# A change to a kernel

A Trainium2 kernel in raw Bass. Each change is traced through the code before it is run; then its result is given, and at the end why.

## The inputs

From the reference program:

~~~python
kernel_name = 'mk_macaron_d1_jaxref_r8_c6a4de'
~~~

The reference program's inputs, by name, type and shape:

~~~text
L0_attn_x: float32 [8, 1024, 128]
L0_attn_Wq: float32 [128, 128]
L0_attn_Wk: float32 [128, 128]
L0_attn_Wv: float32 [128, 128]
L0_attn_Wo: float32 [128, 128]
L0_attn_bo: float32 [128]
L0_ffn_Wg: float32 [8, 128, 512]
L0_ffn_Wu: float32 [8, 128, 512]
L0_ffn_Wd: float32 [8, 512, 128]
~~~

## The kernel

This version passes the check below. Parts that the changes do not touch are left out, as marked.

~~~python
from collections import defaultdict
from contextlib import ExitStack
import concourse.bass as bass
from concourse import mybir
P = 128
F32 = mybir.dt.float32
F16 = mybir.dt.float16
I32 = mybir.dt.int32
ALU = mybir.AluOpType
ACT = mybir.ActivationFunctionType
AX = mybir.AxisListType
LN_EPS = 1e-5
ATT_EPS = 1e-5
HEADS = 16
W_EXP = 4
MIN_EXP = 40
H_EXP = 2 * (7 + W_EXP + 1) - 15
# ... lines 18 to 24 stand in the diff
SPARE = 680
def macaron_program(nc, x_d, wq_d, wk_d, wv_d, wo_d, bo_d, wg_d, wu_d, wd_d, out_d):
    B, L, E = x_d.shape
    X, _, FF = wg_d.shape
    D = E // HEADS
    T = 512
    TT = T // P
    BB = L // T
    NB = B * BB
    SL = FF // P
    NC = X * SL
# ... lines 36 to 50 left out
    seg_of = {fb: s for s, fb in enumerate(segs)}
    NS = len(segs)
    NU = NS * NC
    assert B == 8 and len(seg_of) == 2 * NB
    pe_at, act_at, dve_at, pool_at, sp_at = (defaultdict(list) for _ in range(5))
    load, pair, held = defaultdict(int), {}, {}
# ... lines 57 to 66 left out
    def vector(t, kind, i, n, two=False):
        while True:
            share = room(t, n)
            if share and not (two and any(pair.get(u) == "pool" for u in share)):
                break
            t += 1
        for u, part in share.items():
            load[u] += part
            if two:
                pair[u] = "dve"
        dve_at[t].append((kind, i))
        end = max(share)
        return end + (SPARE - load[end] < 192)
    def gpsimd(t, kind, i, units):
        while any(t + k in pair for k in range(units)):
            t += 1
        pair.update({t + k: "pool" for k in range(units)})
        pool_at[t].append((kind, i))
        return t + units
    def take(t, kind, i, then=None):
        while t in held or t + 1 in held or (then and room(t + 1, T + 64) is None):
            t += 1
        held[t] = held[t + 1] = (kind, i)
        pe_at[t].append((kind, i))
        if then:
            vector(t + 1, then, i, T + 64)
        return t
    normed = {"": 0, "att_": 0}
    def layer_norm(t, i, of):
        t = vector(t, of + "stats", i, SPARE)
        t = vector(t, of + "aggr", i, SPARE // 2)
        pool_at[t].append((of + "rstd", i))
        t = max(t + 2, normed[of])
        for j in range(TT):
            act_at[t + j].append((of + "norm", TT * i + j))
        act_at[t + TT].append((of + "hi", i))
        t = gpsimd(t + TT + 1, of + "lo", i, 1)
# ... lines 104 to 110 stand in the diff
        return t + 6
    load.update({t: -(T + 64) for t in range(NC)})
    for x in range(X):
        for w, lead in (("g", -6), ("u", -5), ("d", 0)):
            t = LATE.get((w, x), max(SL * x + lead, 0))
            if x or w == "d":
                act_at[t].append(("w" + w + "_hi", x))
# ... lines 118 to 122 left out
    for t, kind, i in MAXIMA:
# ... lines 124 to 130 left out
    for s, (f, blk) in enumerate(segs):
        if s:
            layer_norm(NC * s - NORM_LEAD, s, "")
        if s == 0:
            results(NU_A + LAG + 1, 0)
# ... lines 136 to 141 stand in the diff
    t = NC
# ... lines 143 to 157 stand in the diff
            act_at[t + 1].append(("q_evac", a))
            t = take(t + 3, "proj_v", a)
            act_at[t + 1].append(("v_evac", a))
        t += 2
        while (any((t + k - LAG) % NC == 0 for k in range(-4, 8))
               or any(load[t + k] for k in range(1, 4)) or any(act_at[t + k] for k in range(-2, 4))
# ... lines 164 to 171 left out
        sp_at[t].append(("store_k", b))
        for a in blocks_of(b):
            t = vector(t, "phi_q", a, T + 64, True)
        sp_at[t].append(("store_q", b))
        begin = t
        for a in blocks_of(b):
            t = vector(t, "z_scan", a, 2 * T + 64, True)
            z = gpsimd(t, "q_z", a, 1)
        return begin, z
    def att_rounds(b, stored, t, before, rounds):
        begin = v = max(stored + 2, rounds)
        sp_at[t].append(("den_store", b))
        t = max(t + 3, before)
        sp_at[t].append(("den_load", b))
        t = vector(t + 6, "den", b, L + 64)
        act_at[t].append(("den_eps", b))
        recip = vector(t + 1, "recip", b, 7 * P)
        sp_at[recip].append(("rden_store", b))
        sp_at[recip + 2].append(("rden_load", b))
        recip += 6
        v = gpsimd(v, "k_v", b * D, 2)
        sp_at[max(v - 6, stored)] += [("k_rep", b * D), ("q_rep", b * D)]
        for r in range(b * D, (b + 1) * D):
            for j in range(BB):
                v = vector(v, "kv_scan", BB * r + j, 2 * T + 64, True)
            if (r + 1) % D:
                v = gpsimd(v, "q_state", r, 3)
                pool_at[v - 3].append(("k_v", r + 1))
                if r % D:
                    pool_at[v - 3].append(("num_add", r))
                sp_at[max(v - 9, stored)] += [("k_rep", r + 1), ("q_rep", r + 1)]
            else:
                v = gpsimd(v, "q_state", r, 2)
        pool_at[v + 1].append(("num_add", r))
# ... lines 206 to 214 stand in the diff
        if b < B:
            heads.append(att_head(b, NC + LAG + 4 + ATT_STEP * b))
        if b:
            ends = att_rounds(b - 1, *heads[b - 1], *ends)
    FIRST, LAST = -1, NU + LAG + 8
    owed = defaultdict(int)
    for t in exp_at:
        owed.update({t + k: n for k, n in OWED.items()})
    down_in, made = defaultdict(list), 0
    for t in range(LAG, LAST):
        while made < min(NU, t - LAG + 1 - owed[t]) and not (t == made + LAG and (made % NC == 0 or made == NU_A)):
            down_in[t].append(made)
# ... lines 227 to 237 stand in the diff
        wg_hi, wg_lo = sb("wg_hi", [P, NC * P], F16), sb("wg_lo", [P, NC * P], F16)
        wu_hi, wu_lo = sb("wu_hi", [P, NC * P], F16), sb("wu_lo", [P, NC * P], F16)
        wd_hi, wd_lo = sb("wd_hi", [P, NC * P], F16), sb("wd_lo", [P, NC * P], F16)
        x_tok = sb("x_tok", [P, NB * TT, E])
        n_raw = NC * P
        NR = 3
        names = [("k_act", L), ("k_lin", L), ("q_act", L), ("q_lin", L), ("v_T", 2 * L), ("rden", L), ("num", L),
                 ("k_rep", NR * L), ("q_rep", NR * L), ("kv", NR * L)]
        arena = sb("arena", [P, max(3 * n_raw, sum(n for _, n in names))])
        raw_g, raw_u, raw_d = (arena[:, i * n_raw:(i + 1) * n_raw] for i in range(3))
        part, at = {}, 0
        for name, n in names:
            part[name] = arena[:, at:at + n]
# ... lines 251 to 256 stand in the diff
        def h_sb(n):
            return arena[:, 3 * n_raw + n % NHF * T:3 * n_raw + (n % NHF + 1) * T]
        silu_sb = sb("silu_sb", [P, 3, T])
        NH = 8
        h_hi, h_lo = sb("h_hi", [P, NH, T], F16), sb("h_lo", [P, NH, T], F16)
        down_sb, turn_sb = sb("down_sb", [P, T]), sb("turn_sb", [P, T])
        Q32 = 32
# ... lines 264 to 268 left out
        stats = sb("stats", [P, 4, TT, 6])
        mean_var = sb("mean_var", [P, 4, TT, 2])
        var_eps, rstd = sb("var_eps", [P, 4, TT]), sb("rstd", [P, 4, TT])
        shift = sb("shift", [P, 4, TT])
        minus_half = sb("minus_half", [P, TT])
        ident, ones = sb("ident", [P, P]), sb("ones", [P, P])
# ... lines 275 to 283 stand in the diff
        amax_part = sb("amax_part", [P, 3, NP - 1])
# ... lines 285 to 295 stand in the diff
        def piece(w, i):
            return raw_of[w][:, i * n_raw // NP:(i + 1) * n_raw // NP]
        psum = [ctx.enter_context(nc.psum_tensor(f"bank{i}", [P, T], F32)) for i in range(8)]
        NG, NUP = 3, 3
# ... lines 300 to 306 stand in the diff
            if name not in sems:
                sems[name] = ctx.enter_context(nc.semaphore(name))
            return sems[name]
        x_rows = x_d.rearrange("b l e -> (b l) e")
        out_rows = out_d.rearrange("b l e -> (b l) e")
        def block_rows(rows, blk):
            return rows[blk * T:(blk + 1) * T, :].rearrange("(t p) e -> p t e", p=P)
        def x_block(blk):
            return x_tok[:, blk * TT:(blk + 1) * TT, :]
        def x_flat(blk):
            return x_block(blk).rearrange("p t e -> p (t e)")
        def cols(j, n=T):
            return slice(j * n, (j + 1) * n)
        def by_vector(w, x):
            return x == 0 and w != "d" or (w, x) in VECTOR_LOW
        def low_of(w, x):
            return sem(f"w{w}_lo" if by_vector(w, x) else f"w{w}_lo_pool")
# ... lines 324 to 327 left out
            return 16 * (r // D * (D - 1) + r % D)
        block = ctx.enter_context(nc.Block())
        @block.sync
# ... lines 331 to 336 stand in the diff
                if w < 2:
                    sp.dma_start(piece(w, i).rearrange("p (x f) -> p x f", f=FF),
                                 (wg_d, wu_d)[w][pair, :, :].rearrange("x e f -> e x f")).then_inc(sem(f"w{w}_in{i}"), 16)
                else:
                    sp.dma_start(piece(w, i).rearrange("p (c e) -> p c e", e=E),
# ... lines 342 to 345 left out
                for i in range(1, NP):
                    load_w(w, i)
# ... lines 348 to 354 stand in the diff
                for kind, i in sp_at[n]:
                    if kind == "T":
                        sp.wait_ge(sem("lo"), i)
                        if i >= NX:
                            sp.wait_ge(sem("up"), NC * (i - NX + 1))
                        sp.dma_start_transpose(xn[:, i % NX, :, :].rearrange("p h (t q) -> p (h t) q", q=P),
                                               half_tok[:, i % 2, :, :].rearrange("p h n -> p (h n)")
                                               ).then_inc(sem(f"xn_T{i % NX}"), 16)
                    elif kind == "att_T":
                        sp.wait_ge(sem("att_lo"), i + 1)
                        if i >= BB:
                            sp.wait_ge(sem("proj_v"), i - BB + 1)
# ... lines 367 to 369 left out
                    elif kind == "store_k":
                        sp.wait_ge(sem("phi_k"), BB * (i + 1))
                        sp.dma_start(rep_d[i, 0, :, :], ka).then_inc(sem("store_k"), 16)
                    elif kind == "store_q":
                        sp.wait_ge(sem("phi_q"), BB * (i + 1))
                        sp.dma_start(rep_d[i, 1, :, :], qa).then_inc(sem("store_q"), 16)
                    elif kind == "k_rep":
                        b, d = divmod(i, D)
                        sp.wait_ge(sem("store_k"), 16 * (b + 1))
                        if i >= NR:
                            sp.wait_ge(sem("k_v"), BB * (i - NR + 1))
                        src = rep_d[b, 0, :, :].rearrange("(h d) t -> h d t", d=D)[:, d:d + 1, :]
                        sp.dma_start(ring("k_rep", i), src.to_broadcast([HEADS, D, L])).then_inc(sem(f"k_rep{i % NR}"), 16)
                    elif kind == "q_rep":
                        b, d = divmod(i, D)
                        sp.wait_ge(sem("store_q"), 16 * (b + 1))
                        if i >= NR:
                            sp.wait_ge(sem("q_state"), BB * (i - NR + 1))
                        src = rep_d[b, 1, :, :].rearrange("(h d) t -> h d t", d=D)[:, d:d + 1, :]
                        sp.dma_start(ring("q_rep", i), src.to_broadcast([HEADS, D, L])).then_inc(sem(f"q_rep{i % NR}"), 16)
                    elif kind == "den_store":
                        sp.wait_ge(sem("q_z"), BB * (i + 1))
                        sp.dma_start(term_d[i, :, :, :].rearrange("c p t -> p c t"),
                                     ql.rearrange("p (c t) -> p c t", c=D)).then_inc(sem("den_store"), 16)
# ... lines 394 to 400 stand in the diff
                        sp.wait_ge(sem("recip"), i + 1)
                        sp.dma_start(rden_d[i, :, :].rearrange("h (c t) -> c h t", c=D), den_all[:, :]
                                     ).then_inc(sem("rden_store"), 16)
                    elif kind == "rden_load":
                        sp.wait_ge(sem("rden_store"), 16 * (i + 1))
# ... lines 406 to 416 stand in the diff
                            sp.wait_ge(sem("resid"), 16 * (i + 1))
                            sp.dma_start(block_rows(out_rows, blk), x_block(blk)).then_inc(sem("out"), 16)
                        else:
                            for half in range(2):
                                sp.wait_ge(sem("resid_last"), half + 1)
                                sp.dma_start(block_rows(out_rows, blk)[:, cols(half, TT // 2), :],
                                             x_block(blk)[:, cols(half, TT // 2), :]).then_inc(sem("out"), 16)
            sp.wait_ge(sem("out"), 16 * (NB + 1))
        @block.tensor
        def _(pe):
            def take_turn(kind, i):
                before = turn[kind, i] - 1
# ... lines 429 to 431 left out
            def spread(i):
                pe.wait_ge(sem("w_diag"), i + 1)
                take_turn("spread", i)
                for j in range(SPREAD[i][1]):
                    made = pe.matmul(misc_ps[:, cols(j, P)], ones[:, :], max_diag[:, j, :], start=True, stop=True)
                made.then_inc(sem("spread"), 1)
            def norm_T():
                pe.wait_ge(sem("norm"), TT)
                for t in range(TT):
                    made = pe.transpose(down_ps[:, cols(t, P)], xn_tok[:, 0, cols(t, P)], ident[:, :])
                made.then_inc(sem("norm_T"), 1)
# ... lines 443 to 461 left out
            def up(n):
# ... lines 463 to 466 left out
                if n >= NC + NUP:
                    pe.wait_ge(sem("h_lo"), n - NUP - NC + 1)
# ... lines 469 to 475 left out
            def down(n):
                s, c = divmod(n, NC)
                i = n % NH
                pe.wait_ge(sem("h_lo"), n - NC + 1) if n >= NC else pe.wait_ge(sem("h_lo_first"), n + 1)
                if s == 0 and c % SL == 0:
                    pe.wait_ge(sem("wd_hi"), c // SL + 1)
# ... lines 482 to 488 stand in the diff
                if s == 0 and c % SL == 0:
                    pe.wait_ge(low_of("d", c // SL), low_count("d", c // SL))
                pe.matmul(down_ps[:, :], wd_lo[:, cols(c, P)], h_hi[:, i, :], start=False, stop=last
                          ).then_inc(sem("down"), 1)
            def project(w, j):
                pe.matmul(misc_ps[:, :], watt_hi[w][:, :], xa_hi[:, j, :], start=True, stop=False)
# ... lines 495 to 510 left out
            for n in range(FIRST, LAST):
# ... lines 512 to 520 left out
                for i in down_in[n]:
                    down(i)
                for kind, i in pe_at[n]:
                    if kind == "out_T":
# ... lines 525 to 531 stand in the diff
                    elif kind == "proj_k":
                        pe.wait_ge(sem(f"xa_T{i % BB}"), 16 * (i // BB + 1))
                        pe.wait_ge(sem("watt_lo"), 2)
                        take_turn(kind, i)
                        project(1, i % BB).then_inc(sem("proj_k"), 1)
                    elif kind == "proj_q":
                        pe.wait_ge(sem("watt_lo"), 1)
                        take_turn(kind, i)
                        project(0, i % BB).then_inc(sem("proj_q"), 1)
                    elif kind == "proj_v":
                        pe.wait_ge(sem("watt_lo"), 3)
# ... lines 543 to 555 stand in the diff
                        pe.transpose(misc_ps[:, 0:P], watt_raw[i][:, :], ident[:, :]).then_inc(sem("watt_T"), 1)
                    elif kind == "watt_spread":
                        pe.wait_ge(sem("watt_diag"), i + 1)
                        take_turn(kind, i)
                        pe.matmul(misc_ps[:, 0:P], ones[:, :], max_diag[:, 0, :], start=True, stop=True
                                  ).then_inc(sem("watt_spread"), 1)
        @block.scalar
        def _(act):
            def norm(blk, t, k, out):
                act.activation(xn_tok[:, k // 2, cols(t, P)], x_tok[:, blk * TT + t, :], ACT.Identity,
                               bias=shift[:, k, t:t + 1], scale=rstd[:, k, t:t + 1]).then_inc(sem(out), 1)
            def weight_high(w, hi, raw, of, x):
                late = int(x >= X // NP)
                act.wait_ge(sem("w_scale"), (1, 3)[late] if w != "d" else (2, 4)[late])
                act.activation(hi[:, cols(x, FF)], raw[:, cols(x, FF)], ACT.Copy, scale=scale[of[late]]
                               ).then_inc(sem(f"w{w}_hi"), 1)
# ... lines 572 to 580 left out
            def high(n):
                act.wait_ge(sem("h"), n + 1)
                if n >= NH:
                    act.wait_ge(sem("down"), n - NH + 1)
                act.activation(h_hi[:, n % NH, :], up_ps[n % NUP][:, :] if n >= NC else h_sb(n), ACT.Copy).then_inc(sem("h_hi"), 1)
# ... lines 586 to 599 stand in the diff
            for t in range(TT):
                norm(0, t, 0, "norm")
            act.wait_ge(sem("norm_T"), 1)
            act.activation(xn_hi[:, 0, :], down_ps[:, :], ACT.Copy).then_inc(sem("hi"), 1)
            weight_high("g", wg_hi, raw_g, G, 0)
            weight_high("u", wu_hi, raw_u, U, 0)
            for n in range(FIRST, LAST):
# ... lines 607 to 614 left out
                for kind, i in act_at[n]:
# ... lines 616 to 627 left out
                    elif kind == "hi":
                        act.wait_ge(sem("norm"), TT * (i + 1))
                        if i >= 3:
                            act.wait_ge(sem(f"xn_T{i % NX}"), 16 * ((i - 3) // NX + 1 if i % NX else (i - 2) // NX))
                        act.activation(half_tok[:, i % 2, 0, :], xn_tok[:, 0, :], ACT.Copy).then_inc(sem("hi"), 1)
# ... lines 633 to 639 left out
                    elif kind == "att_hi":
                        act.wait_ge(sem("att_norm"), TT * (i + 1))
                        if i >= BB:
                            act.wait_ge(sem(f"xa_T{i % BB}"), 16 * (i // BB))
                        act.activation(half_tok[:, 2 + i % 2, 0, :], xn_tok[:, 1, :], ACT.Copy).then_inc(sem("att_hi"), 1)
                    elif kind == "k_evac":
# ... lines 646 to 652 left out
                        act.activation(kl[:, cols(j)], misc_ps[:, :], ACT.Relu, scale=unscale[K]).then_inc(sem("k_evac"), 1)
                    elif kind == "q_evac":
# ... lines 655 to 659 left out
                        act.activation(qa[:, cols(j)], misc_ps[:, :], ACT.Copy, scale=unscale[Q])
                        act.activation(ql[:, cols(j)], misc_ps[:, :], ACT.Relu, scale=unscale[Q]).then_inc(sem("q_evac"), 1)
                    elif kind == "v_evac":
                        b, j = divmod(i, BB)
# ... lines 664 to 671 stand in the diff
                        act.wait_ge(sem("q_evac"), BB * (i + 1))
                        act.activation(qa[:, :], qa[:, :], ACT.Exp).then_inc(sem("exp_q"), 1)
                    elif kind == "den_eps":
                        act.wait_ge(sem("den"), i + 1)
                        act.activation(den_all[:, :], den_all[:, :], ACT.Identity, bias=att_eps).then_inc(sem("den_eps"), 1)
                    elif kind == "watt_copy":
                        act.wait_ge(sem("watt_T"), i + 1)
                        act.activation(watt_t[i][:, :], misc_ps[:, 0:P], ACT.Copy).then_inc(sem("watt_copy"), 1)
                    elif kind == "watt_hi":
                        act.wait_ge(sem("watt_scale"), i + 1)
                        act.activation(watt_hi[i][:, :], watt_t[i][:, :], ACT.Copy, scale=scale[Q + i]
                                       ).then_inc(sem("watt_hi"), 1)
        @block.vector
        def _(dve):
            def norm_stats(blk, k, out):
                for t in range(TT):
                    made = dve.bn_stats(stats[:, k, t, :], x_tok[:, blk * TT + t, :])
                made.then_inc(sem(out), 1)
            def norm_aggr(k, done, value, out):
                dve.wait_ge(sem(done), value)
                for t in range(TT):
                    made = dve.bn_aggr(mean_var[:, k, t, :], stats[:, k, t, :])
                made.then_inc(sem(out), 1)
            def piece_max(w, i, to):
                dve.wait_ge(sem(f"w{w}_in{i}"), 16)
                dve.tensor_reduce(to, piece(w, i), AX.X, ALU.max, apply_absolute_value=True).then_inc(sem("w_max"), 1)
            def diagonal(i):
                k, m = SPREAD[i]
                dve.wait_ge(sem("w_max"), (2, 3, 9, 12)[i])
                if i > 1:
                    parts = amax_part[:, 0:2, :] if m == 2 else amax_part[:, 2:3, :]
                    dve.tensor_reduce(cells(0, k, m), parts, AX.X, ALU.max).then_inc(sem("w_row"), 1)
# ... lines 704 to 706 left out
                for j in range(m):
                    made = dve.tensor_scalar(max_diag[:, j, :], ident[:, :], amax_row[k + j], None, ALU.mult)
                made.then_inc(sem("w_diag"), 1)
            def take_scale(k, m, out):
                made = dve.tensor_reduce(cells(1, k, m), misc_ps[:, 0:m * P].rearrange("p (m q) -> p m q", q=P), AX.X, ALU.max)
                made.then_inc(sem("scale_step"), 1)
                chain["scale"] += 1
                dve.wait_ge(sem("scale_step"), chain["scale"])
                for j in range(k, k + m):
                    made = dve.tensor_scalar(pow2[j].bitcast(I32), amax_all[j].bitcast(I32), EXP_MASK, None, ALU.bitwise_and)
                made.then_inc(sem("scale_step"), 1)
                chain["scale"] += 1
                dve.wait_ge(sem("scale_step"), chain["scale"])
                for j in range(k, k + m):
                    made = dve.tensor_scalar(unscale[j], pow2[j], 2.0 ** -MIN_EXP, 2.0 ** -W_EXP, ALU.max, ALU.mult)
                made.then_inc(sem("scale_step"), 1)
                chain["scale"] += 1
                dve.wait_ge(sem("scale_step"), chain["scale"])
                dve.reciprocal(cells(3, k, m), cells(4, k, m)).then_inc(sem(out), 1)
# ... lines 726 to 728 left out
            def group_scales(z):
                dve.wait_ge(sem("w_scale"), 1 + 2 * z)
                dve.tensor_scalar(h_first[z], scale[G[z]], 2.0 ** -H_EXP, None, ALU.mult)
                dve.tensor_scalar(gu_unscale[z], unscale[G[z]], unscale[U[z]], 0.5 * 2.0 ** H_EXP, ALU.mult, ALU.mult
                                  ).then_inc(sem("h_first"), 1)
            def group_out(z):
                dve.wait_ge(sem("w_scale"), 2 + 2 * z)
                dve.wait_ge(sem("h_first"), z + 1)
                dve.tensor_tensor(out_scale[z], gu_unscale[z], unscale[DN[z]], ALU.mult).then_inc(sem("out_scale"), 1)
            def weight_low(w, hi, lo, raw, of, x):
                dve.wait_ge(sem(f"w{w}_hi"), x + 1)
                dve.scalar_tensor_tensor(lo[:, cols(x, FF)], raw[:, cols(x, FF)], scale[of[x >= X // NP]], hi[:, cols(x, FF)],
                                         ALU.mult, ALU.subtract).then_inc(low_of(w, x), 1)
            def h(n):
                dve.wait_ge(sem("silu"), n + 1)
                dve.wait_ge(sem("up"), n + 1)
                if n == 0 or n == NU_A:
                    dve.wait_ge(sem("h_first"), group(n) + 1)
                elif n == NC:
                    dve.wait_ge(sem("h_scales"), 1)
                if NHF <= n < NC:
                    dve.wait_ge(sem("h_lo_first"), n - NHF + 1)
                dve.scalar_tensor_tensor(up_ps[n % NUP][:, :] if n >= NC else h_sb(n), silu_sb[:, n % 3, :], (h_scale if n >= NC else h_first)[group(n)],
                                         up_ps[n % NUP][:, :],
                                         ALU.mult, ALU.mult).then_inc(sem("h"), 1)
            def low(n):
# ... lines 755 to 760 stand in the diff
            norm_aggr(0, "stats", 1, "mean_var")
            for w in range(2):
                piece_max(w, 0, amax_row[w])
# ... lines 764 to 766 left out
            dve.tensor_tensor(xn_lo[:, 0, :], down_ps[:, :], xn_hi[:, 0, :], ALU.subtract).then_inc(sem("lo_first"), 1)
# ... lines 768 to 774 left out
            for n in range(FIRST, LAST):
# ... lines 776 to 779 left out
                for kind, i in dve_at[n]:
# ... lines 781 to 797 left out
                    elif kind == "h_scales":
                        dve.wait_ge(sem("out_scale"), 2)
                        dve.tensor_tensor(out_scale[2], out_scale[0], out_scale[1], ALU.max).then_inc(sem("out_scale"), 1)
                        dve.wait_ge(sem("out_scale"), 3)
                        dve.reciprocal(out_rec, out_scale[2]).then_inc(sem("out_rec"), 1)
                        dve.wait_ge(sem("out_rec"), 1)
                        for z in range(2):
                            made = dve.tensor_scalar(h_scale[z], out_scale[z], out_rec, h_first[z], ALU.mult, ALU.mult)
                        made.then_inc(sem("h_scales"), 1)
                    elif kind == "stats":
                        f, blk = segs[i]
# ... lines 809 to 823 stand in the diff
                            dve.wait_ge(sem("out_T"), half + 1)
                            dve.tensor_tensor(x, bank[:, cols(half, T // 2)], x, ALU.add).then_inc(sem("resid_last"), 1)
                    elif kind == "att_stats":
                        dve.wait_ge(sem("resid"), 16 * (seg_of[1, i] + 2))
# ... lines 828 to 857 left out
                    elif kind == "den":
                        dve.wait_ge(sem("den_load"), 16 * (i + 1))
                        if i:
                            dve.wait_ge(sem("rden_store"), 16 * i)
                        dve.tensor_reduce(den_all[:, :], rden.rearrange("p (d t) -> p t d", d=D), AX.X, ALU.add
                                          ).then_inc(sem("den"), 1)
# ... lines 864 to 873 stand in the diff
                                          ).then_inc(sem("watt_row"), 1)
                        dve.wait_ge(sem("watt_row"), i + 1)
                        if i:
                            dve.wait_ge(sem("watt_spread"), i)
                        else:
                            dve.wait_ge(sem("spread"), 4)
                        dve.tensor_scalar(max_diag[:, 0, :], ident[:, :], amax_row[Q + i], None, ALU.mult
                                          ).then_inc(sem("watt_diag"), 1)
# ... lines 882 to 887 stand in the diff
                                                 ALU.mult, ALU.subtract).then_inc(sem("watt_lo"), 1)
        @block.gpsimd
        def _(pool):
            def row_scale(k, of, i):
                pool.wait_ge(sem(of + "mean_var"), i + 1)
                pool.tensor_scalar(var_eps[:, k, :], mean_var[:, k, :, 1], LN_EPS, None, ALU.add).then_inc(sem("pool_step"), 1)
# ... lines 894 to 899 left out
                pool.tensor_tensor(shift[:, k, :], shift[:, k, :], rstd[:, k, :], ALU.mult).then_inc(sem(of + "shift"), 1)
# ... lines 901 to 905 left out
            def low(n):
                pool.wait_ge(sem("h_hi"), n + 1)
                if n >= NH:
                    pool.wait_ge(sem("down"), n - NH + 1)
                pool.tensor_tensor(h_lo[:, n % NH, :], h_sb(n), h_hi[:, n % NH, :], ALU.subtract).then_inc(sem("h_lo_first"), 1)
# ... lines 911 to 919 left out
            for n in range(FIRST, LAST):
                if 0 <= n - 1 < NC:
                    low(n - 1)
                for kind, i in pool_at[n]:
# ... lines 924 to 926 left out
                        weight_low("u", wu_hi, wu_lo, raw_u, i)
                    elif kind == "wd_lo":
# ... lines 929 to 935 stand in the diff
                                       ).then_inc(sem("resid"), 16)
                    elif kind == "rstd":
# ... lines 938 to 940 left out
                    elif kind == "lo":
                        pool.wait_ge(sem("hi"), i + 1)
                        pool.tensor_tensor(half_tok[:, i % 2, 1, :], xn_tok[:, 0, :], half_tok[:, i % 2, 0, :], ALU.subtract
                                           ).then_inc(sem("lo"), 1)
                    elif kind == "att_lo":
# ... lines 946 to 957 stand in the diff
                        pool.wait_ge(sem("phi_q"), i + 1)
                        pool.tensor_tensor(ql[:, cols(j)], qa[:, cols(j)], kl[:, cols(j)], ALU.mult).then_inc(sem("q_z"), 1)
                    elif kind == "k_v":
                        b, d = divmod(i, D)
                        pool.wait_ge(sem(f"k_rep{i % NR}"), 16 * (i // NR + 1))
                        pool.wait_ge(sem("v_evac"), BB * (b + 1))
# ... lines 964 to 967 left out
                        for j in range(BB):
                            pool.tensor_tensor(ring("kv", i)[:, cols(j)], ring("k_rep", i)[:, cols(j)],
                                               v_T[:, cols(b % 2 * BB + j)],
                                               ALU.mult).then_inc(sem("k_v"), 1)
                    elif kind == "q_state":
                        b, d = divmod(i, D)
                        pool.wait_ge(sem(f"q_rep{i % NR}"), 16 * (i // NR + 1))
                        if d == 0 and b:
                            pool.wait_ge(sem("wo"), BB * b)
                        pool.wait_ge(sem("kv_scan"), BB * (i + 1))
                        for j in range(BB):
                            state = ring("kv", i)[:, cols(j)]
                            pool.tensor_tensor(state if d else num[:, cols(j)], ring("q_rep", i)[:, cols(j)], state, ALU.mult
                                               ).then_inc(sem("q_state"), 1)
                    elif kind == "att_out":
                        pool.wait_ge(sem("num_add"), added(i * D + D - 1))
                        pool.wait_ge(sem("rden_load"), 16 * (i + 1))
                        for j in range(BB):
                            pool.tensor_tensor(num[:, cols(j)], num[:, cols(j)], rden[:, cols(j)], ALU.mult
                                               ).then_inc(sem("att_out"), 1)
                    elif kind == "num_add":
# ... lines 989 to 991 left out
                        pool.dma_start(num, ring("kv", i), accum_op=ALU.add).then_inc(sem("num_add"), 16)
_INS = ['L0_attn_x', 'L0_attn_Wq', 'L0_attn_Wk', 'L0_attn_Wv', 'L0_attn_Wo', 'L0_attn_bo',
        'L0_ffn_Wg', 'L0_ffn_Wu', 'L0_ffn_Wd']
def kernel(**inputs):
# ... lines 996 to 1001 left out
    for name in _INS:
        a = _np.ascontiguousarray(inputs[name])
        arrays[f"in_{name}"] = a
        args.append(nc.dram_tensor(f"in_{name}", a.shape, _mybir.dt.from_np(a.dtype), kind="ExternalInput").ap())
# ... lines 1006 to 1010 left out
~~~

## The check

Each version is built for the chip and then run in the instruction-level simulator with its race detector on. The run must end, and the outputs must be finite and agree with the reference within bounds. A version can fail by a data race, a semaphore race, a deadlock, NaN or inf, wrong values, a read of memory that it has not written, or a refusal by the build. The simulator fills memory that was never written with NaN and refuses most reads of bytes that still belong to an earlier tile. The race detector takes semaphore waits and drains, with what follows from them, as order. Queue order serves between TensorE's matmuls and transposes, except in the row-tile case below; on another engine it does not order a compute instruction's write after an earlier compute instruction's read, whatever the distance. It also counts as data races, when nothing orders them, two engines on one PSUM bank and 32-partition quadrant, reads included; two matmuls from different row tiles of one tiling mode into one bank and quadrant; and two Pool instructions in which different Q7 cores both read or both write the same 16 partitions, the cores being counted from each operand's start partition. A wait on an engine's compute instruction covers its earlier compute instructions. Most reads of SBUF or PSUM bytes last written under another tensor's name are refused, padding included.

## Change 1, to the kernel above

~~~diff
--- before.py
+++ after.py
@@ -18,7 +18,7 @@
 EXP_MASK = 0x7F800000
 LAG = 4
 ATT_STEP = 102
-NORM_LEAD = 18
+NORM_LEAD = 15
 OWED = {-3: 1, -2: 2, -1: 3, 0: 4, 1: 1, 2: -1, 3: -1, 4: -1, 5: -1}
 EXP_LOAD = 800
 TURNED = 8
@@ -104,7 +104,9 @@
         sp_at[t].append((of + "T", i))
         normed[of] = t
         return t + 1
+    evacs = []
     def results(t, e):
+        evacs.append((t - 1, "down", e))
         t = vector(t, "turn", e, T + 64)
         sp_at[t].append(("turn_out", e))
         pool_at[t + 3].append(("resid", e))
@@ -136,6 +138,7 @@
         if s + 1 < NS:
             t = results(NC * (s + 1) + LAG + 1, s + 1)
         else:
+            evacs.append((NC * NS + LAG, "down", NS))
             t = take(NC * NS + LAG + 1, "out_T", NS, "resid")
         if f == 2:
             sp_at[t].append(("out", s + 1))
@@ -143,15 +146,13 @@
     for i, w in enumerate("qkvo"):
         t = take(t + 3, "watt_T", i)
         act_at[t + 1].append(("watt_copy", i))
-        if w != "o":
-            t = vector(t + 2, "watt_max", i, SPARE)
-            t = take(t + 1, "watt_spread", i, "watt_scale")
-            act_at[t + 3].append(("watt_hi", i))
-            vector(t + 4, "watt_lo", i, 256)
+        t = vector(t + 2, "watt_max", i, SPARE)
+        t = take(t + 1, "watt_spread", i, "watt_scale")
+        act_at[t + 3].append(("watt_hi", i))
+        vector(t + 4, "watt_lo", i, 256)
     def att_head(b, at):
         for j, a in enumerate(blocks_of(b)):
             t = layer_norm(max(at + 8 * j, NC * (seg_of[1, a] + 1) + LAG + TURNED), a, "att_")
-            gpsimd(t, "x_bias", a, 1)
             t = take(t + 4, "proj_k", a)
             act_at[t + 1].append(("k_evac", a))
             t = take(t + 3, "proj_q", a)
@@ -206,9 +207,21 @@
         u = v + 5
         t = max(u, recip)
         t = gpsimd(t, "att_out", b, 2)
+        act_at[t].append(("out_hi", b))
+        t = gpsimd(t + 1, "out_lo", b, 2)
         for a in blocks_of(b):
-            t = take(t + 2, "wo", a, "att_resid")
-        assert t + 2 <= NC * seg_of[2, b * BB] - NORM_LEAD
+            t += 1
+            while t in held or t + 1 in held or any((t + 1 + k - LAG) % NC == 0 for k in range(-5, 6)):
+                t += 1
+            held[t] = held[t + 1] = ("wo", a)
+            pe_at[t].append(("wo", a))
+            act_at[t + 1].append(("wo_evac", a))
+            evacs.append((t + 1, "wo", a))
+            v = vector(t + 2, "wo_turn", a, T + 64)
+            sp_at[v].append(("wo_turn_out", a))
+            pool_at[v + 2].append(("att_resid", a))
+            assert v + 5 <= NC * seg_of[2, a] - NORM_LEAD
+            t += 4
         return t, u
     exp_at, heads, ends = [], [], (0, 0)
     for b in range(B + 1):
@@ -227,11 +240,12 @@
             made += 1
     assert made == NU
     consumer = {"out_T": "resid", "proj_k": "k_evac", "proj_q": "q_evac",
-                "proj_v": "v_evac", "wo": "att_resid", "watt_T": "watt_copy",
+                "proj_v": "v_evac", "wo": "wo_evac", "watt_T": "watt_copy",
                 "watt_spread": "watt_scale", "spread": "w_scale"}
     turns = [("spread", 0)]
     turns += [held[t] for t in sorted(held) if held.get(t - 1) != held[t]]
     turn = {use: i for i, use in enumerate(turns)}
+    evac = {(kind, i): n + 1 for n, (_, kind, i) in enumerate(sorted(evacs))}
     with ExitStack() as ctx:
         def sb(name, shape, dt=F32):
             return ctx.enter_context(nc.sbuf_tensor(name, shape, dt))
@@ -251,6 +265,8 @@
             at += n
         ka, kl, qa, ql = part["k_act"], part["k_lin"], part["q_act"], part["q_lin"]
         v_T, rden, num = part["v_T"], part["rden"], part["num"]
+        out_half = rden.bitcast(F16)
+        out_hi, out_lo = out_half[:, 0:L], out_half[:, L:2 * L]
         def ring(name, i):
             return part[name][:, i % NR * L:(i % NR + 1) * L]
         NHF = 4
@@ -275,9 +291,8 @@
         max_diag = sb("max_diag", [P, 2, P])
         watt_raw = [sb(f"w{w}_raw", [P, P]) for w in "qkvo"]
         watt_t = [sb(f"w{w}_T", [P, P]) for w in "qkvo"]
-        watt_hi = [sb(f"w{w}_hi", [P, P], F16) for w in "qkv"]
-        watt_lo = [sb(f"w{w}_lo", [P, P], F16) for w in "qkv"]
-        bo_all = sb("bo_all", [P, P])
+        watt_hi = [sb(f"w{w}_hi", [P, P], F16) for w in "qkvo"]
+        watt_lo = [sb(f"w{w}_lo", [P, P], F16) for w in "qkvo"]
         den_all = sb("den_all", [P, HEADS * L // P])
         warm = sb("warm", [P, TT])
         scal = sb("scal", [P, 64])
@@ -285,11 +300,12 @@
         def col(i):
             return scal[:, i:i + 1]
         def cells(j, k, m=1):
-            return scal[:, 9 * j + k:9 * j + k + m]
-        amax_row, amax_all, pow2, scale, unscale = ([cells(j, k) for k in range(9)] for j in range(5))
-        G, U, DN, Q, K, V = (0, 2), (1, 3), (4, 5), 6, 7, 8
-        h_first, h_scale, gu_unscale = [col(45), col(46)], [col(47), col(48)], [col(49), col(50)]
-        out_scale, out_rec, att_eps = [col(51), col(52), col(53)], col(54), col(55)
+            return scal[:, 10 * j + k:10 * j + k + m]
+        amax_row, amax_all, pow2, scale, unscale = ([cells(j, k) for k in range(10)] for j in range(5))
+        G, U, DN, Q, K, V, O = (0, 2), (1, 3), (4, 5), 6, 7, 8, 9
+        h_first, h_scale, gu_unscale = [col(50), col(51)], [col(52), col(53)], [col(54), col(55)]
+        out_scale, out_rec, att_eps = [col(56), col(57), col(58)], col(59), col(60)
+        out_unscale, bo_col = col(61), col(62)
         def group(n):
             return int(n % NC >= NU_A)
         raw_of = (raw_g, raw_u, raw_d)
@@ -300,7 +316,7 @@
         gate_ps, up_ps, down_ps, misc_ps = psum[0:3], psum[3:6], psum[6], psum[7]
         rep_d = nc.dram_tensor("rep_scratch", (B, 2, P, L), F32, kind="Internal").ap()
         term_d = nc.dram_tensor("term_scratch", (B, D, P, P), F32, kind="Internal").ap()
-        turn_d = nc.dram_tensor("turn_scratch", (NS, T, E), F32, kind="Internal").ap()
+        turn_d = nc.dram_tensor("turn_scratch", (NS + NB, T, E), F32, kind="Internal").ap()
         rden_d = nc.dram_tensor("rden_scratch", (B, HEADS, L), F32, kind="Internal").ap()
         sems = {}
         def sem(name):
@@ -331,6 +347,12 @@
         def _(sp):
             def load_x(blk):
                 sp.dma_start(x_block(blk), block_rows(x_rows, blk)).then_inc(sem(f"x_in{blk}"), 16)
+            def turn_out(kind, i, to):
+                sp.wait_ge(sem("turn"), evac[kind, i])
+                for k in range(P // Q32):
+                    sp.dma_start(turn_d[to, :, cols(k, Q32)].rearrange("(s p) n -> p s n", p=Q32),
+                                 turn_sb[cols(k, Q32), :].rearrange("p (s n) -> p s n", n=Q32)
+                                 ).then_inc(sem("turn_out"), 16)
             load_x(0)
             def load_w(w, i):
                 pair = slice(i * X // NP, (i + 1) * X // NP)
@@ -348,7 +370,7 @@
             load_x(1)
             for i, src in enumerate((wq_d, wk_d, wv_d, wo_d)):
                 sp.dma_start(watt_raw[i][:, :], src).then_inc(sem(f"watt_in{i}"), 16)
-            sp.dma_start(bo_all[:, :], bo_d.rearrange("(a e) -> a e", a=1).to_broadcast([P, E])).then_inc(sem("bo_in"), 16)
+            sp.dma_start(bo_col, bo_d.rearrange("(e a) -> e a", a=1)).then_inc(sem("bo_in"), 16)
             for blk in range(2, NB):
                 load_x(blk)
             for n in range(FIRST, LAST):
@@ -394,7 +416,7 @@
                     elif kind == "den_load":
                         sp.wait_ge(sem("den_store"), 16 * (i + 1))
                         if i:
-                            sp.wait_ge(sem("att_out"), BB * i)
+                            sp.wait_ge(sem("wo"), BB * i)
                         sp.dma_start(rden, term_d[i, :, :, :].rearrange("c (h d) t -> (c h) (d t)", d=D)
                                      ).then_inc(sem("den_load"), 16)
                     elif kind == "rden_store":
@@ -406,11 +428,9 @@
                         src = rden_d[i, :, :].rearrange("h (a t) -> h a t", a=1)
                         sp.dma_start(rden, src.to_broadcast([HEADS, D, L])).then_inc(sem("rden_load"), 16)
                     elif kind == "turn_out":
-                        sp.wait_ge(sem("turn"), i + 1)
-                        for k in range(P // Q32):
-                            sp.dma_start(turn_d[i, :, cols(k, Q32)].rearrange("(s p) n -> p s n", p=Q32),
-                                         turn_sb[cols(k, Q32), :].rearrange("p (s n) -> p s n", n=Q32)
-                                         ).then_inc(sem("turn_out"), 16)
+                        turn_out("down", i, i)
+                    elif kind == "wo_turn_out":
+                        turn_out("wo", i, NS + i)
                     elif kind == "out":
                         blk = segs[i - 1][1]
                         if i < NS:
@@ -482,7 +502,7 @@
                 if n == 0:
                     pe.wait_ge(sem("lo_first"), 1)
                 if n == NU_A or c == 0 and s:
-                    pe.wait_ge(sem("down_evac"), s + 1)
+                    pe.wait_ge(sem("evac"), evac["down", s])
                 first, last = c == 0 or n == NU_A, c == NC - 1 or n == NU_A - 1
                 pe.matmul(down_ps[:, :], wd_hi[:, cols(c, P)], h_hi[:, i, :], start=first, stop=False)
                 pe.matmul(down_ps[:, :], wd_hi[:, cols(c, P)], h_lo[:, i, :], start=False, stop=False)
@@ -525,7 +545,7 @@
                         take_turn(kind, i)
                         for t in range(TT):
                             if t % 2 == 0:
-                                pe.wait_ge(sem("down_evac"), i + 1 + t // 2)
+                                pe.wait_ge(sem("evac"), evac["down", i] + t // 2)
                             made = pe.transpose((misc_ps, gate_ps[0])[t // 2][:, cols(t, P)], down_sb[:, cols(t, P)], ident[:, :])
                             if t % 2:
                                 made.then_inc(sem("out_T"), 1)
@@ -543,13 +563,14 @@
                         take_turn(kind, i)
                         project(2, i % BB).then_inc(sem("proj_v"), 1)
                     elif kind == "wo":
-                        pe.wait_ge(sem("att_out"), i + 1)
-                        pe.wait_ge(sem("watt_copy"), 4)
+                        pe.wait_ge(sem("out_lo"), i // BB + 1)
+                        pe.wait_ge(sem("watt_lo"), 4)
                         take_turn(kind, i)
-                        for t in range(TT):
-                            made = pe.matmul(misc_ps[:, cols(t, P)], num[:, cols(i % BB * TT + t, P)], watt_t[3][:, :],
-                                             start=True, stop=True)
-                        made.then_inc(sem("wo"), 1)
+                        j = cols(i % BB)
+                        pe.matmul(misc_ps[:, :], watt_hi[3][:, :], out_hi[:, j], start=True, stop=False)
+                        pe.matmul(misc_ps[:, :], watt_hi[3][:, :], out_lo[:, j], start=False, stop=False)
+                        pe.matmul(misc_ps[:, :], watt_lo[3][:, :], out_hi[:, j], start=False, stop=True
+                                  ).then_inc(sem("wo"), 1)
                     elif kind == "watt_T":
                         pe.wait_ge(sem(f"watt_in{i}"), 16)
                         take_turn(kind, i)
@@ -586,14 +607,14 @@
             def down_evac(e):
                 act.wait_ge(sem("down"), NC * e if e else NU_A)
                 if e:
-                    act.wait_ge(sem("turn"), e)
+                    act.wait_ge(sem("turn"), evac["down", e] - 1)
                 act.wait_ge(sem("out_scale"), min(e + 1, 3))
                 if e < NS:
-                    act.activation(down_sb[:, :], down_ps[:, :], ACT.Copy, scale=out_scale[min(e, 2)]).then_inc(sem("down_evac"), 1)
+                    act.activation(down_sb[:, :], down_ps[:, :], ACT.Copy, scale=out_scale[min(e, 2)]).then_inc(sem("evac"), 1)
                 else:
                     for half in range(2):
                         act.activation(down_sb[:, cols(half, T // 2)], down_ps[:, cols(half, T // 2)], ACT.Copy,
-                                       scale=out_scale[2]).then_inc(sem("down_evac"), 1)
+                                       scale=out_scale[2]).then_inc(sem("evac"), 1)
             act.wait_ge(sem("pool_half"), 1)
             act.activation(warm[:, :], minus_half[:, :], ACT.Silu)
             act.wait_ge(sem("shift"), 1)
@@ -664,8 +685,18 @@
                         act.wait_ge(sem("proj_v"), i + 1)
                         if b > 1:
                             act.wait_ge(sem("k_v"), BB * D * (b - 1))
-                        act.activation(v_T[:, cols(b % 2 * BB + j)], misc_ps[:, :], ACT.Copy, scale=unscale[V]
-                                       ).then_inc(sem("v_evac"), 1)
+                        act.activation(v_T[:, cols(b % 2 * BB + j)], misc_ps[:, :], ACT.Copy).then_inc(sem("v_evac"), 1)
+                    elif kind == "out_hi":
+                        act.wait_ge(sem("att_out"), BB * (i + 1))
+                        act.activation(out_hi, num, ACT.Copy).then_inc(sem("out_hi"), 1)
+                    elif kind == "wo_evac":
+                        act.wait_ge(sem("wo"), i + 1)
+                        act.wait_ge(sem("turn"), evac["wo", i] - 1)
+                        if i == 0:
+                            act.wait_ge(sem("bo_in"), 16)
+                            act.wait_ge(sem("out_unscale"), 1)
+                        act.activation(down_sb[:, :], misc_ps[:, :], ACT.Identity, bias=bo_col, scale=out_unscale
+                                       ).then_inc(sem("wo_evac"), 1)
                     elif kind == "exp":
                         act.wait_ge(sem("k_evac"), BB * (i + 1))
                         act.activation(ka[:, :], ka[:, :], ACT.Exp).then_inc(sem("exp_k"), 1)
@@ -755,6 +786,10 @@
                 dve.wait_ge(sem("h_hi"), n + 1)
                 dve.tensor_tensor(h_lo[:, n % NH, :], up_ps[n % NUP][:, :], h_hi[:, n % NH, :], ALU.subtract
                                   ).then_inc(sem("h_lo"), 1)
+            def turn_squares(kind, i):
+                if evac[kind, i] > 1:
+                    dve.wait_ge(sem("turn_out"), 16 * (P // Q32) * (evac[kind, i] - 1))
+                dve.transpose(turn_sb[:, :], down_sb[:, :]).then_inc(sem("turn"), 1)
             chain = {"scale": 0}
             dve.wait_ge(sem("x_in0"), 16)
             norm_stats(0, 0, "stats")
@@ -809,15 +844,16 @@
                         if f == 1:
                             dve.wait_ge(sem(f"x_in{blk}"), 16)
                         else:
-                            dve.wait_ge(sem("att_resid"), blk + 1)
+                            dve.wait_ge(sem("att_resid"), 16 * (blk + 1))
                         norm_stats(blk, i % 2, "stats")
                     elif kind == "aggr":
                         norm_aggr(i % 2, "stats", i + 1, "mean_var")
                     elif kind == "turn":
-                        dve.wait_ge(sem("down_evac"), i + 1)
-                        if i:
-                            dve.wait_ge(sem("turn_out"), 16 * (P // Q32) * i)
-                        dve.transpose(turn_sb[:, :], down_sb[:, :]).then_inc(sem("turn"), 1)
+                        dve.wait_ge(sem("evac"), evac["down", i])
+                        turn_squares("down", i)
+                    elif kind == "wo_turn":
+                        dve.wait_ge(sem("wo_evac"), i + 1)
+                        turn_squares("wo", i)
                     elif kind == "resid":
                         for half in range(2):
                             x, bank = x_flat(segs[-1][1])[:, cols(half, T // 2)], (misc_ps, gate_ps[0])[half]
@@ -864,10 +900,6 @@
                     elif kind == "recip":
                         dve.wait_ge(sem("den_eps"), i + 1)
                         dve.reciprocal(den_all[:, :], den_all[:, :]).then_inc(sem("recip"), 1)
-                    elif kind == "att_resid":
-                        dve.wait_ge(sem("wo"), i + 1)
-                        dve.wait_ge(sem("x_bias"), i + 1)
-                        dve.tensor_tensor(x_flat(i), misc_ps[:, :], x_flat(i), ALU.add).then_inc(sem("att_resid"), 1)
                     elif kind == "watt_max":
                         dve.wait_ge(sem("watt_copy"), i + 1)
                         dve.tensor_reduce(amax_row[Q + i], watt_t[i][:, :], AX.X, ALU.max, apply_absolute_value=True
@@ -882,6 +914,9 @@
                     elif kind == "watt_scale":
                         dve.wait_ge(sem("watt_spread"), i + 1)
                         take_scale(Q + i, 1, "watt_scale")
+                        if Q + i == O:
+                            dve.wait_ge(sem("watt_scale"), i + 1)
+                            dve.tensor_tensor(out_unscale, unscale[V], unscale[O], ALU.mult).then_inc(sem("out_unscale"), 1)
                     elif kind == "watt_lo":
                         dve.wait_ge(sem("watt_hi"), i + 1)
                         dve.scalar_tensor_tensor(watt_lo[i][:, :], watt_t[i][:, :], scale[Q + i], watt_hi[i][:, :],
@@ -929,7 +964,7 @@
                         weight_low("d", wd_hi, wd_lo, raw_d, i)
                     elif kind == "resid":
                         blk = segs[max(i - 1, 0)][1]
-                        pool.wait_ge(sem("turn_out"), 16 * (P // Q32) * (i + 1))
+                        pool.wait_ge(sem("turn_out"), 16 * (P // Q32) * evac["down", i])
                         if i:
                             pool.wait_ge(sem("resid"), 16 * i)
                         pool.dma_start(x_block(blk), turn_d[i, :, :].rearrange("(t p) e -> p t e", p=P), accum_op=ALU.add
@@ -946,12 +981,15 @@
                         pool.wait_ge(sem("att_hi"), i + 1)
                         pool.tensor_tensor(half_tok[:, 2 + i % 2, 1, :], xn_tok[:, 1, :], half_tok[:, 2 + i % 2, 0, :],
                                            ALU.subtract).then_inc(sem("att_lo"), 1)
-                    elif kind == "x_bias":
-                        if i == 0:
-                            pool.wait_ge(sem("bo_in"), 16)
-                        pool.wait_ge(sem("att_norm"), TT * (i + 1))
-                        bias = bo_all[:, :].rearrange("p (a e) -> p a e", a=1).to_broadcast([P, TT, E])
-                        pool.tensor_tensor(x_block(i), x_block(i), bias, ALU.add).then_inc(sem("x_bias"), 1)
+                    elif kind == "att_resid":
+                        pool.wait_ge(sem("turn_out"), 16 * (P // Q32) * evac["wo", i])
+                        pool.dma_start(x_block(i), turn_d[NS + i, :, :].rearrange("(t p) e -> p t e", p=P), accum_op=ALU.add
+                                       ).then_inc(sem("att_resid"), 16)
+                    elif kind == "out_lo":
+                        pool.wait_ge(sem("out_hi"), i + 1)
+                        for j in range(BB):
+                            made = pool.tensor_tensor(out_lo[:, cols(j)], num[:, cols(j)], out_hi[:, cols(j)], ALU.subtract)
+                        made.then_inc(sem("out_lo"), 1)
                     elif kind == "q_z":
                         j = i % BB
                         pool.wait_ge(sem("z_scan"), i + 1)
~~~

### Trace

**Step 1. Hunks in order.**
- `NORM_LEAD` goes from 18 to 15.
- A list `evacs` collects `(t - 1, "down", e)` in `results`, `(NC * NS + LAG, "down", NS)` for the last, and `(t + 1, "wo", a)` in the attention rounds.
- Wo now gets `watt_max`, `watt_spread`, `watt_scale`, `watt_hi` and `watt_lo`; `x_bias` goes from the schedule.
- `att_rounds` gains `out_hi`, `out_lo`, `wo_evac`, `wo_turn`, `wo_turn_out` and a Pool `att_resid`.
- `consumer["wo"]` becomes `wo_evac`; `evac` numbers the sorted `evacs` from 1.
- `out_hi` and `out_lo` are fp16 views of `rden`. `watt_hi`/`watt_lo` have four members, `bo_all` goes, and `scal` is renumbered with ten columns per row.
- `turn_d` grows by NB planes. `turn_out` becomes a helper over `evac`. The bias loads to `bo_col`.
- `den_load` waits on `wo` instead of `att_out`.
- `down`, `out_T`, `down_evac` and `turn` move from `down_evac` to semaphore `evac` with values from the `evac` table.
- `wo` becomes three matmuls into `misc_ps`. `v_evac` loses its scale.
- ACT, DVE and Pool get the new handlers; the old `att_resid` and `x_bias` handlers go.

**Step 2. Space and columns.** `bo_all` frees 128×4 = 512 bytes per partition; two more `[P, P]` fp16 tiles take 2×256 = 512. Growth is zero. `cells(4, 9)` is column 49, `h_first` starts at 50, and `bo_col` is 62 of 64. No overlap.

**Step 3. Is `out_hi` legal over `rden`?** `rden` has L fp32 words, hence 2L fp16 elements, and `[0:L]` and `[L:2L]` fit. Pool's `att_out` still reads `rden`, so does ACT overwrite it early? `act.wait_ge(sem("att_out"), BB * (i + 1))` covers every one of the BB multiplies. Pool's `out_lo` waits on `out_hi`, so it follows both. The next `den_load` refills `rden` only after `sp.wait_ge(sem("wo"), BB * i)`, and each `wo` increment sits on its third matmul. The views are safe.

**Step 4. Is `num` rewritten while `out_hi` or `out_lo` reads it?** The next head's first `q_state` has `pool.wait_ge(sem("wo"), BB * b)`. Those matmuls waited on `out_lo`, which waited on `out_hi`. Both reads are done.

**Step 5. The wo arithmetic.** Formerly `num` was stationary and gave tokens by features. Now `watt_hi[3]` is stationary, giving features by tokens, so the bias is per partition and `bo_col` `[P, 1]` fits. V is left scaled, and `out_unscale = unscale[V] * unscale[O]` restores it; it waits on `watt_scale` at i+1, which is 4. The three matmuls fill one bank, `misc_ps`, with start on the first only. The Trainium skill allows one bank per output and needs the first to clear the bits; both hold.

**Step 6. `misc_ps` turns.** The table gives `wo` the consumer `wo_evac`. The body of `take_turn` after `before` is left out, but the table evidently names a semaphore for each kind. The ACT handler does increment `wo_evac`, once per block.

**Step 7. The numbering of `evac`.** `evac = {(kind, i): n + 1 for n, (_, kind, i) in enumerate(sorted(evacs))}` is one sequence over both kinds, "down" and "wo". Which semaphores count that sequence? `turn_squares` increments `turn` for both kinds, so `turn` does. `turn_out` gets 64 per entry for both kinds (four DMAs of 16), so it does as well, and waits such as `evac["wo", i] - 1` on `turn` agree. The remaining question is semaphore `evac`.

**Step 8. Who increments `evac`?** In print: `down_evac(e)` once for e < NS and twice (two halves) for e = NS. The `wo_evac` handler, shown whole, ends `scale=out_unscale).then_inc(sem("wo_evac"), 1)`. It adds nothing to `evac`. So after down evacuation e (below NS) the semaphore holds e + 1, however many wo evacuations have run.

**Step 9. Who waits on it?** DVE's `turn`: `dve.wait_ge(sem("evac"), evac["down", i])`. PE's `down`: `pe.wait_ge(sem("evac"), evac["down", s])`. PE's `out_T`: `evac["down", i] + t // 2`.
- First trip: i = 0, with no wo before it, gives `evac["down", 0]` = 1; the semaphore reaches 1. It passes.
- Any down e sorted before the first wo: needed e + 1, held e + 1. It passes.
- Middle: let e be the first down sorted after wo block 0 (or after w ≥ 1 of them). The table gives e + 1 + w. ACT's evacuation e raises the semaphore only to e + 1. DVE waits for at least e + 2.

**Step 10. Could a later down evacuation supply the missing counts?** `down_evac(e + 1)` has `act.wait_ge(sem("turn"), evac["down", e + 1] - 1)`, and that value includes the `turn` of down e, which DVE cannot issue because it stands at the wait of step 9. PE stands too: the first `down` of segment e waits for the same e + 1 + w, so it never produces the `down` count that evacuation e + 1 also needs. The cycle closes: DVE and PE wait for ACT's next `evac`; ACT waits for DVE's `turn`.

**Step 11. Does a wo surely precede some down?** The order of `segs` is left out, but `assert v + 5 <= NC * seg_of[2, a] - NORM_LEAD` puts each block's wo before its second feed-forward segment. Each later segment's down evacuation follows. At the last, `evac["down", NS]` = NS + 1 + NB, while the most the semaphore can ever hold is NS + 2; B = 8 makes NB at least 8. The shortage holds on every schedule.

**Step 12. Other places before the stall.** `att_resid` on Pool waits on `turn_out` for its own entry and accumulates into `x_block(i)`; the norm's reads of that block lie upstream through the projections. `down_sb` is rewritten only after `turn` reaches the previous entry, and `turn_sb` only after `turn_out` does. The bias load gives one fp32 per partition, with `bo_in` waited at wo 0. The `v + 5` assertion with lead 15 depends on omitted lines and cannot be evaluated; nothing printed shows it failing.

**Step 13. Weighing.** The new views, scales and matmuls close. What remains is `evac`, whose waits count both kinds while only down evacuations increment it. The first down evacuation after the first wo should leave DVE, PE and ACT waiting on each other, with finite data and no race met earlier in print. The forecast is a deadlock.

Verdict before the run: it deadlocks (chance of passing: 3 in 100).

### Result

The version deadlocked.

~~~text
DeadlockException: Deadlock detected!
simulate(): machine quiescent with 40 timeline(s) still parked — deadlock:
  core 0 I-15446: parked on SemWait { wait: SyncWait { sync_type: semaphore, id: 174, ant_name: Some("gate"), wait_mode: sem_ge_imm, wait_value: Some(231), wait_reg: None }, receive_overhead_ns: 4 }
  core 0 I-22435: parked on SemWait { wait: SyncWait { sync_type: semaphore, id: 186, ant_name: Some("evac"), wait_mode: sem_ge_imm, wait_value: Some(9), wait_reg: None }, receive_overhead_ns: 11 }
  core 0 I-234: parked on SemWait { wait: SyncWait { sync_type: semaphore, id: 133, ant_name: Some("turn"), wait_mode: sem_ge_imm, wait_value: Some(9), wait_reg: None }, receive_overhead_ns: 0 }
  core 0 I-27637: parked on SemWait { wait: SyncWait { sync_type: semaphore, id: 161, ant_name: Some("wo"), wait_mode: sem_ge_imm, wait_value: Some(2), wait_reg: None }, receive_overhead_ns: 8 }
  core 0 I-3926: parked on SemWait { wait: SyncWait { sync_type: semaphore, id: 186, ant_name: Some("evac"), wait_mode: sem_ge_imm, wait_value: Some(9), wait_reg: None }, receive_overhead_ns: 29 }
[cut]
~~~

## Trying a fix

Steps 7 to 10 found it: waits on `evac` for 9 count one wo entry, but down evacuations supply 8; `turn` 9 and `gate` 231 likely stall downstream. The message is cut. Separately, `att_resid` DMAs share one semaphore unordered, unlike `resid`; a Pool wait orders them.

~~~diff
--- before.py
+++ after.py
@@ -503,5 +503,5 @@
                     pe.wait_ge(sem("lo_first"), 1)
                 if n == NU_A or c == 0 and s:
-                    pe.wait_ge(sem("evac"), evac["down", s])
+                    pe.wait_ge(sem("evac"), s + 1)
                 first, last = c == 0 or n == NU_A, c == NC - 1 or n == NU_A - 1
                 pe.matmul(down_ps[:, :], wd_hi[:, cols(c, P)], h_hi[:, i, :], start=first, stop=False)
@@ -546,5 +546,5 @@
                         for t in range(TT):
                             if t % 2 == 0:
-                                pe.wait_ge(sem("evac"), evac["down", i] + t // 2)
+                                pe.wait_ge(sem("evac"), i + 1 + t // 2)
                             made = pe.transpose((misc_ps, gate_ps[0])[t // 2][:, cols(t, P)], down_sb[:, cols(t, P)], ident[:, :])
                             if t % 2:
@@ -850,5 +850,5 @@
                         norm_aggr(i % 2, "stats", i + 1, "mean_var")
                     elif kind == "turn":
-                        dve.wait_ge(sem("evac"), evac["down", i])
+                        dve.wait_ge(sem("evac"), i + 1)
                         turn_squares("down", i)
                     elif kind == "wo_turn":
@@ -984,4 +984,6 @@
                     elif kind == "att_resid":
                         pool.wait_ge(sem("turn_out"), 16 * (P // Q32) * evac["wo", i])
+                        if i:
+                            pool.wait_ge(sem("att_resid"), 16 * i)
                         pool.dma_start(x_block(i), turn_d[NS + i, :, :].rearrange("(t p) e -> p t e", p=P), accum_op=ALU.add
                                        ).then_inc(sem("att_resid"), 16)
~~~

All three waits on `evac` now use its down-only count, while `turn` and `turn_out` keep the combined numbering and `wo_evac` keeps its own. The added Pool wait names an earlier issued DMA, so it closes no cycle. No space changes. The remaining risk is a fault after the first wo that the deadlock hid, such as the left-out `take_turn` counts or an order of ticks that differs from `evacs`. A pass is more likely than not. Chance of passing: 77 in 100.

The patched version deadlocked.

~~~text
DeadlockException: Deadlock detected!
simulate(): machine quiescent with 18 timeline(s) still parked — deadlock:
  Core 0: DVE waits for PL, PL waits for PE, PE waits for DVE.
  Core 0: DVE is stuck at I-22443 (TensorScalarPtr, kernel.py:892): k_v (Sem158) is 18 and must be >= 19. PL I-27644 (TensorTensor, kernel.py:1009) would add 1, but comes 5 instructions after I-27637, where PL is stuck; 109 more instructions would add to it.
  Core 0: PL is stuck at I-27637 (EventSemaphore, just before kernel.py:1020): wo (Sem161) is 1 and must be >= 2. PE I-3986 (Matmult, kernel.py:572) would add 1, but comes 9 instructions after I-3974, where PE is stuck; 14 more instructions would add to it.
  Core 0: PE is stuck at I-3974 (Matmult, kernel.py:491): h_lo (Sem188)
~~~

### A second try, on top of the first

The first fault is gone: the run no longer names `evac`, and a second deadlock that it hid now shows. DVE, likely at a `kv_scan`, needs `k_v` 19 and has 18, so round 8 is multiplied and round 9 is not. Pool queues `k_v` 9 behind `q_state` 8, which needs `wo` >= BB * 1 = 2 and has 1. PE's second `wo` follows a matmul waiting for `h_lo`, a DVE product; the message is cut there. The change moved `wo` later, behind `out_hi`, `out_lo` and wider gaps, but kept the old wait. That wait protects `num`, which `wo` no longer reads: `out_hi` and `out_lo` do. The repair must order `q_state` after those two reads only. `out_lo` at b supplies both, since it waited on `out_hi`; moving the rounds would shift the whole schedule.

~~~diff
--- before.py
+++ after.py
@@ -1014,5 +1014,5 @@
                         pool.wait_ge(sem(f"q_rep{i % NR}"), 16 * (i // NR + 1))
                         if d == 0 and b:
-                            pool.wait_ge(sem("wo"), BB * b)
+                            pool.wait_ge(sem("out_lo"), b)
                         pool.wait_ge(sem("kv_scan"), BB * (i + 1))
                         for j in range(BB):
~~~

Head 0 has finished `out_lo`, since its first `wo` ran, so Pool passes its printed stop and issues `k_v` 9; DVE and PE follow. `den_load` still waits on `wo`, so the fp16 views over `rden` stay guarded. The new wait is on Pool's own earlier instruction. The risks are a later head whose `out_lo` is scheduled after the next `q_state`, or another order of queues that this stall hid. A pass is somewhat more likely than not. Chance of passing: 66 in 100.

The patched version passed the check.

The run confirms that the three down-only waits and the `out_lo` wait together end both deadlocks, in the simulator; the patched version was not run on a chip. The patch cures both faults and keeps the change, and the Pool wait before `q_state` now orders less than `wo` did. The added `att_resid` wait was never tested alone, so its need is unproven; it gives up the overlap of two accumulating DMAs.

## Why change 1 failed

The first rule comes from the code: a wait ends only if increments that do not themselves depend on it can reach its value. The `evac` table numbers two kinds of evacuation in one sequence, and only `down_evac` raised the semaphore of that name. Before the change, `down_evac` counted down evacuations alone. The table stays right for `turn` and `turn_out`, which both kinds raise. A chip would hang too on this one: by the code, the next increment of `evac` needs `down` matmuls and a `turn` that stand behind the very waits that lack it.

The second rule: on an in-order queue, a wait must not depend on work that itself needs something queued behind that wait. Pool's first `q_state` of a head held back the next `k_v`, which DVE needed before it could serve PE. The old `wo` wait was right while the `wo` matmuls read `num`, and their place in the schedule, soon after `att_out`, let it end. Once `out_hi` and `out_lo` are the readers of `num`, their completion is all that its next writer has to await.

The trace in hindsight. Steps 8 and 9 decided the first fault: the wo handler adds nothing to `evac`. Step 10 has the halt's last link wrong: "ACT waits for DVE's `turn`". ACT was likely parked on `gate` before reaching that wait; the `turn` wait for 9 is likely SP's `turn_out`. The stall stands.

The second fault was within reach of step 4. It asked whether the `wo` wait protects `num`, and it does, but not whether PE can reach that `wo` while Pool stands there. The first message already showed the wait: I-27637 on `wo` for 2, which the second message places on Pool.

Step 12 closed Pool's `att_resid` without asking whether two accumulating DMAs in flight share one semaphore. The patched version orders them, and no run shows whether it had to.

Step 6 guessed at `take_turn`'s unseen body. The simulator ran, so the doubt about the `v + 5` assertion is settled: it held. Step 11's NS + 1 + NB against NS + 2 recounts correctly.

To carry over. When waits are renumbered from a table that merges two event kinds, list every increment of each semaphore waited on and check that both kinds raise that very semaphore, by name. When a change moves work later, recheck each wait on it: what it protects now, and what is queued behind it.
